# A change to a kernel

A Trainium2 kernel in Tile. Each change is traced through the code before it is run; then its result is given, and at the end why.

## The inputs

From the reference program:

~~~python
kernel_name = 'mk_adj_preln_d2_adj_128_641b36'
def setup_inputs(seed: int = 0):
    np.random.seed(seed)
    _w = jnp.asarray
    def _rec_inputs():
        import jax
        import jax.numpy as jnp
        _gk = jax.random.key(seed)
        x = -0.003407 + 1.001 * jax.random.normal(jax.random.fold_in(_gk, 1), (3327, 128), jnp.float32)
        _a = jax.random.bernoulli(jax.random.fold_in(_gk, 2), 0.00961827, (3327, 3327))
        _a = jnp.logical_or(_a, jnp.swapaxes(_a, -1, -2))
        _a = jnp.logical_or(_a, jnp.eye(3327, dtype=bool))
        _af = _a.astype(jnp.float32)
        _af = _af * jax.random.uniform(jax.random.fold_in(_gk, 3), (3327, 3327), jnp.float32, 0.05, 1)
        adj = _af
        return x, adj
    x, adj = _rec_inputs()
    def _L0_gnn_setup():
        import jax, jax.numpy as jnp
        import numpy as np
        N = 1024
        IN_DIM = 128
        OUT_DIM = 128
        HEADS = 4
        def _gatv2_head(x, A_shape, w1, w2, a, Wlin):
            x1 = x @ w1
            x2 = x @ w2
            E = jax.nn.leaky_relu(x1[:, None, :] + x2[None, :, :], negative_slope=0.01)
            s = E @ a
            s = jnp.tanh(s / 8.0) * 8.0
            s = jnp.exp(s) * A_shape
            s = s / jnp.sum(s, axis=-1, keepdims=True)
            out = s @ x @ Wlin.T
            return jax.nn.leaky_relu(out, negative_slope=0.01)
        key = jax.random.key(seed)
        ks = jax.random.split(key, 7)
        x = jax.random.normal(ks[0], (N, IN_DIM), dtype=jnp.float32)
        A_shape = jax.random.uniform(ks[1], (N, N), dtype=jnp.float32)
        w1 = jax.random.normal(ks[2], (HEADS, IN_DIM, OUT_DIM), dtype=jnp.float32)
        w2 = jax.random.normal(ks[3], (HEADS, IN_DIM, OUT_DIM), dtype=jnp.float32)
        a = jax.random.normal(ks[4], (HEADS, OUT_DIM), dtype=jnp.float32)
        Wlin = jax.random.normal(ks[5], (HEADS, OUT_DIM, IN_DIM), dtype=jnp.float32) * (1.0 / np.sqrt(IN_DIM))
        w = jax.random.normal(ks[6], (OUT_DIM * HEADS, OUT_DIM), dtype=jnp.float32)
        return {'x': x, 'A_shape': A_shape, 'w1': w1, 'w2': w2, 'a': a, 'Wlin': Wlin, 'w': w}
    _L0_gnn_all = _L0_gnn_setup()
    _L0_gnn_in = {k: v for k, v in _L0_gnn_all.items() if k in ('w1', 'w2', 'a', 'Wlin', 'w', )}
    del _L0_gnn_all
    def _L1_gnn_setup():
        import jax, jax.numpy as jnp
        import numpy as np
        N = 8192
        IN_DIM = 128
        OUT_DIM = 128
        EDGE_P = 0.002
        key = jax.random.key(seed)
        k1, k2, k3, k4 = jax.random.split(key, 4)
        H = jax.random.normal(k1, (N, IN_DIM), dtype=jnp.float32)
        A = (jax.random.uniform(k2, (N, N)) < EDGE_P).astype(jnp.float32)
        limit = np.sqrt(6.0 / (IN_DIM + OUT_DIM)).astype(np.float32)
        W = jax.random.uniform(k3, (OUT_DIM, IN_DIM), minval=-limit, maxval=limit, dtype=jnp.float32)
        bound = 1.0 / np.sqrt(IN_DIM)
        b = jax.random.uniform(k4, (OUT_DIM,), minval=-bound, maxval=bound, dtype=jnp.float32)
        return {'H': H, 'A': A, 'W': W, 'b': b}
    _L1_gnn_all = _L1_gnn_setup()
    _L1_gnn_in = {k: v for k, v in _L1_gnn_all.items() if k in ('W', 'b', )}
    del _L1_gnn_all
    return {
        "x": x,
        "adj": adj,
        "L0_gnn_w1": _L0_gnn_in["w1"],
        "L0_gnn_w2": _L0_gnn_in["w2"],
        "L0_gnn_a": _L0_gnn_in["a"],
        "L0_gnn_Wlin": _L0_gnn_in["Wlin"],
        "L0_gnn_w": _L0_gnn_in["w"],
        "L1_gnn_W": _L1_gnn_in["W"],
        "L1_gnn_b": _L1_gnn_in["b"],
    }
~~~

## The kernel

This version passes the check below. Parts that the changes do not touch are left out, as marked.

~~~python
from contextlib import ExitStack
import concourse.bass as bass
import concourse.tile as tile
from concourse import mybir
from concourse.bass import ds
from concourse.masks import make_identity
from concourse._compat import with_exitstack
F32 = mybir.dt.float32
AF = mybir.ActivationFunctionType
OP = mybir.AluOpType
AX = mybir.AxisListType
PSUM = bass.MemoryType.PSUM
P = 128
SLOPE = 0.01
CAP = 8.0
EPS = 1e-5
BANK = 512
def _inv_sqrt(nc, pool, out, v):
    shape = list(v.shape)
    root = pool.tile(shape, F32, name="is_root")
    nc.scalar.activation(root, v, AF.Sqrt)
    r = pool.tile(shape, F32, name="is_r")
    nc.vector.reciprocal(r, root)
    q = pool.tile(shape, F32, name="is_q")
    nc.vector.tensor_mul(q, r, r)
    nc.vector.tensor_mul(q, q, v)
    nc.vector.tensor_scalar(q, q, -0.5, 1.5, op0=OP.mult, op1=OP.add)
    nc.vector.tensor_mul(out, r, q)
def _norm_relu(nc, pool, out, x):
    _, nb, d = x.shape
    big = [P, nb, d]
    tot = pool.tile([P, nb], F32, name="ln_tot")
    nc.vector.tensor_reduce(tot, x, AX.X, OP.add)
    mean = pool.tile([P, nb], F32, name="ln_mean")
    nc.vector.tensor_scalar(mean, tot, 1.0 / d, None, op0=OP.mult)
    nc.vector.tensor_sub(out, x, mean[:, :, None].to_broadcast(big))
    sq = pool.tile(big, F32, name="ln_sq")
    nc.scalar.activation(sq, out, AF.Square)
    sqs = pool.tile([P, nb], F32, name="ln_sqs")
    nc.vector.tensor_reduce(sqs, sq, AX.X, OP.add)
    var = pool.tile([P, nb], F32, name="ln_var")
    nc.vector.tensor_scalar(var, sqs, 1.0 / d, EPS, op0=OP.mult, op1=OP.add)
    rstd = pool.tile([P, nb], F32, name="ln_rstd")
# ... lines 44 to 47 left out
SLOTS = 32
EXTRA = 40
HALF = 64
OVT = 3
FOUND = 2
FEAT = 64
BODY = 648
ROW = FEAT + BODY + FEAT
PROJ = 133
COLS = 645
WIDE = 712
WORK = 133
def _dense_layer0(tc, nc, x, adj, w1, w2, a, wlin, w, x_sb, ident):
    NP, D = x.shape
    H = w1.shape[0]
    NB = NP // P
    BIG = [P, NB, D]
    parts, at = [], 0
# ... lines 66 to 73 left out
    with ExitStack() as l0:
        res = l0.enter_context(tc.tile_pool(name="d_res", bufs=1))
        h_sb = res.tile(BIG, F32, name="d_h")
        hT = res.tile([P, NP], F32, name="d_hT")
        x2T = res.tile([P, H, NP], F32, name="d_x2T")
        w1_sb = res.tile([P, H, D], F32, name="d_w1")
        wlinT = res.tile([P, H, D], F32, name="d_wlinT")
        w_sb = res.tile([P, H, D], F32, name="d_w")
        aT = res.tile([P, H], F32, name="d_aT")
        lin = res.tile([P, H, P], F32, name="d_lin")
        sel = res.tile([P, H, 63], F32, name="d_sel")
        nc.scalar.dma_start(w1_sb, w1.rearrange("h k d -> k h d"))
        nc.scalar.dma_start(w_sb, w.rearrange("(h k) d -> k h d", k=P))
        with tc.tile_pool(name="d_pre", bufs=1) as pre, tc.tile_pool(
            name="d_pre_ps", bufs=4, space=PSUM
        ) as pre_ps:
            w2_sb = pre.tile([P, H, D], F32, name="d_w2")
            nc.scalar.dma_start(w2_sb, w2.rearrange("h k d -> k h d"))
            wlin_sb = pre.tile([P, H, D], F32, name="d_wlin")
            nc.scalar.dma_start(wlin_sb, wlin.rearrange("h o d -> o h d"))
            a_sb = pre.tile([H, D], F32, name="d_a")
            nc.scalar.dma_start(a_sb, a)
            pt = pre_ps.tile([P, H, P], F32, name="d_pre_t")
# ... lines 97 to 99 left out
            pt = pre_ps.tile([P, H, P], F32, name="d_pre_t")
# ... lines 101 to 106 left out
            for b0 in range(0, NB, 4):
                n = min(4, NB - b0)
                pt = pre_ps.tile([P, 4, P], F32, name="d_pre_t")
# ... lines 110 to 112 left out
                for h in range(H):
                    px = pre_ps.tile([P, BANK], F32, name="d_pre_x")
                    nc.tensor.matmul(px[:, :n * P], w2_sb[:, h, :], hT[:, b0 * P:(b0 + n) * P], start=True, stop=True)
                    nc.scalar.copy(x2T[:, h, b0 * P:(b0 + n) * P], px[:, :n * P])
        blk = l0.enter_context(tc.tile_pool(name="d_blk", bufs=1))
        rpool = l0.enter_context(tc.tile_pool(name="d_rpool", bufs=4))
        spool = l0.enter_context(tc.tile_pool(name="d_spool", bufs=2))
        tpool = l0.enter_context(tc.tile_pool(name="d_tpool", bufs=2))
        ps_sc = l0.enter_context(tc.tile_pool(name="d_ps_sc", bufs=2, space=PSUM))
        ps_tr = l0.enter_context(tc.tile_pool(name="d_ps_tr", bufs=1, space=PSUM))
        ps_acc = l0.enter_context(tc.tile_pool(name="d_ps_acc", bufs=1, space=PSUM))
        x_flat = x_sb.rearrange("p b d -> p (b d)")
        with tc.For_i(0, NB, 1) as ib:
            adjb = blk.tile([P, NP], F32, name="d_adjb")
            nc.sync.dma_start(adjb, adj[ds(ib * P, P), :])
            hTb = blk.tile([P, P], F32, name="d_hTb")
            nc.vector.tensor_copy(hTb, hT[:, ds(ib * P, P)])
            pu = ps_tr.tile([P, H, P], F32, name="d_tr")
            for h in range(H):
                nc.tensor.matmul(pu[:, h, :], w1_sb[:, h, :], hTb, start=True, stop=True)
            x1T = blk.tile([P, H, P], F32, name="d_x1T")
            nc.vector.tensor_copy(x1T, pu)
            pp = ps_acc.tile([P, P], F32, name="d_acc")
            for h in range(H):
                nc.tensor.matmul(pp[:, h:h + 1], x1T[:, h, :], aT[:, h:h + 1], start=True, stop=True)
            bias = blk.tile([P, H], F32, name="d_bias")
            nc.vector.tensor_scalar(bias, pp[:, :H], SLOPE / CAP, None, op0=OP.mult)
            outT = blk.tile([P, H, P], F32, name="d_outT")
            for h in range(H):
                s = spool.tile([P, NP], F32, name="d_s")
                for c0, width in parts:
                    chunks = [(o, min(BANK, width - o)) for o in range(0, width, BANK)]
                    ps = ps_sc.tile([P, 3, BANK], F32, name="d_ps")
                    for c, (o, n) in enumerate(chunks):
                        nc.tensor.matmul(ps[:, c, :n], lin[:, h, :], x2T[:, h, c0 + o:c0 + o + n], start=True, stop=False)
                    for m in range(32):
                        rs = []
                        for g in range(4):
                            r = rpool.tile([P, 3 * BANK - 256], F32, name="d_r")
# ... lines 152 to 171 left out
                tot = tpool.tile([P, 1], F32, name="d_tot")
                nc.vector.scalar_tensor_tensor(s, s, 1.0, adjb, op0=OP.mult, op1=OP.mult, accum_out=tot)
                inv = tpool.tile([P, 1], F32, name="d_inv")
                nc.vector.reciprocal(inv, tot)
                pa = ps_acc.tile([P, P], F32, name="d_acc")
                for j0 in range(0, NB, 4):
                    n = min(4, NB - j0)
                    pt = ps_tr.tile([P, 4, P], F32, name="d_tr")
                    for k in range(n):
                        nc.tensor.transpose(pt[:, k, :], s[:, (j0 + k) * P:(j0 + k + 1) * P], ident)
                    sT = tpool.tile([P, 4, P], F32, name="d_sT")
# ... lines 183 to 185 left out
                aggT = tpool.tile([P, P], F32, name="d_aggT")
                nc.vector.tensor_copy(aggT, pa)
                po = ps_tr.tile([P, 4, P], F32, name="d_tr")
                nc.tensor.matmul(po[:, 0, :], aggT, wlinT[:, h, :], start=True, stop=True)
                o1 = tpool.tile([P, P], F32, name="d_o1")
                nc.vector.tensor_scalar(o1, po[:, 0, :], inv, None, op0=OP.mult)
                o2 = tpool.tile([P, P], F32, name="d_o2")
                nc.vector.scalar_tensor_tensor(o2, o1, SLOPE, o1, op0=OP.mult, op1=OP.max)
                pq = ps_tr.tile([P, 4, P], F32, name="d_tr")
                nc.tensor.transpose(pq[:, 0, :], o2, ident)
                nc.vector.tensor_copy(outT[:, h, :], pq[:, 0, :])
            py = ps_acc.tile([P, P], F32, name="d_acc")
# ... lines 198 to 200 left out
def _sparse_layers(tc, nc, x, adj, w1, w2, a, wlin, w, gw, gb, gb_sb, gwT, x_sb, dinv, flag, ident, out):
    NP, D = x.shape
    H = w1.shape[0]
    NB = NP // P
    BIG = [P, NB, D]
    SEG = NP // 64
    NT = 32
    NG = 9
    WT = 8
    NW = NT // WT
    LATE = 1
    with ExitStack() as l0:
        res = l0.enter_context(tc.tile_pool(name="res", bufs=1))
        dram = l0.enter_context(tc.tile_pool(name="dram", bufs=1, space=bass.MemoryType.DRAM))
        tables = [dram.tile([(NP + 1) * ROW], F32, name=f"table{k}") for k in range(2)]
        hT_d = dram.tile([P, NP], F32, name="hT_d")
        xn_d = dram.tile([NP, D], F32, name="xn_d")
        part1_d = dram.tile([D, NP], F32, name="part1_d")
        part2_d = dram.tile([D, NP], F32, name="part2_d")
        NS = -(-NB // 4)
        TURN = NP * P + HALF
        AT_d = dram.tile([NB * TURN], F32, name="AT_d")
        w1_sb = res.tile([P, H, D], F32, name="w1_sb")
        wlinT = res.tile([P, H, D], F32, name="wlinT")
        w_sb = res.tile([P, H, D], F32, name="w_sb")
        sel = res.tile([P, H, 33], F32, name="sel")
        p_all = res.tile([P, NB, 2 * H], F32, name="p_all")
        code = res.tile([P, NP], mybir.dt.uint16, name="code")
        epos = res.tile([P, 2 * FOUND], F32, name="epos")
        rolled = res.tile([P, P], F32, name="rolled")
        tmask = res.tile([P, 16], F32, name="tmask")
        modsel = res.tile([P, P], F32, name="modsel")
        qmask = res.tile([P, 8], F32, name="qmask")
        hoff = res.tile([P, 2], F32, name="hoff")
        lower = res.tile([P, P], F32, name="lower")
        first = res.tile([P, 16], F32, name="first")
        rowid = res.tile([P, 1], F32, name="rowid")
        flags = res.tile([P, 2 * NB], F32, name="flags")
        pa = l0.enter_context(tc.tile_pool(name="pa", bufs=1))
        pb = l0.enter_context(tc.tile_pool(name="pb", bufs=2))
        pat = l0.enter_context(tc.tile_pool(name="pat", bufs=3))
        ph = l0.enter_context(tc.tile_pool(name="ph", bufs=2))
        pr = l0.enter_context(tc.tile_pool(name="pr", bufs=2))
        pv = l0.enter_context(tc.tile_pool(name="pv", bufs=1))
        pe_ = l0.enter_context(tc.tile_pool(name="pe", bufs=1))
        ps_tr = l0.enter_context(tc.tile_pool(name="ps_tr", bufs=2, space=PSUM))
        ps_z = l0.enter_context(tc.tile_pool(name="ps_z", bufs=2, space=PSUM))
        ps_s = l0.enter_context(tc.tile_pool(name="ps_s", bufs=1, space=PSUM))
        ps_a = l0.enter_context(tc.tile_pool(name="ps_a", bufs=1, space=PSUM))
        ones = pv.tile([P, D], F32, name="xn")
# ... lines 251 to 272 left out
        def bank():
            return ps_tr.tile([P, 4, P], F32, name="tr").rearrange("p a b -> p (a b)")
        def inv_root(y, v):
            n = v.shape[1]
            yi, vi = y.bitcast(mybir.dt.int32), v.bitcast(mybir.dt.int32)
            nc.vector.tensor_scalar(yi, vi, 1, None, op0=OP.arith_shift_right)
            nc.vector.tensor_scalar(yi, yi, -1.0, float(0x5F3759DF), op0=OP.mult, op1=OP.add)
            yield
            q = pb.tile([P, n], F32, name="q")
            for _ in range(3):
                nc.vector.tensor_mul(q, y, y)
                nc.vector.scalar_tensor_tensor(q, q, -0.5, v, op0=OP.mult, op1=OP.mult)
                nc.vector.scalar_tensor_tensor(y, q, 1.5, y, op0=OP.add, op1=OP.mult)
                yield
        def finished(b):
            return max(0, 4 * (b // 4) - 2)
        def load(b):
            blks[b].adjb = pa.tile([P, NP], F32, name="adjb")
            nc.sync.dma_start(blks[b].adjb, adj[b * P:(b + 1) * P, :])
        def prep(b, k):
            adjb = blks[b].adjb
            csum = pb.tile([P, 6], F32, name="csum")
            sums = [4]
            deg = pb.tile([P, 1], F32, name="deg")
            yield
            def tables_step(j0):
                n = min(4, NB - j0)
                pt = ps_tr.tile([P, 4, P], F32, name="tr")
                for q in range(n):
                    nc.tensor.transpose(pt[:, q, :], adjb[:, (j0 + q) * P:(j0 + q + 1) * P], ident)
                at = pat.tile([P, 4, P], F32, name="at") if b else blks[0].at[j0 // 4 % 4]
# ... lines 304 to 310 left out
            def known_step(j0, js, at):
# ... lines 312 to 316 left out
                if j0 == 0:
                    k.part1 = pb.tile([P, P], F32, name="part1", bufs=1)
# ... lines 319 to 324 left out
            def known_on():
                known[:] = [f for f in known if next(f, "end") != "end"]
            SOME = 8 + 4 * 32
            cand = pb.tile([P, 2, SOME + 4 * 32], F32, name="cand", bufs=1)
# ... lines 329 to 336 left out
            for sgm in range(64):
                if sgm % 32 == 0:
                    codes = pa.tile([P, 2, part], mybir.dt.uint16, name="codes")
                    for i in range(2):
# ... lines 341 to 344 left out
                        if lo < hi:
                            diag = pb.tile([P, P], F32, name="lq", bufs=1)[:, :hi - lo]
# ... lines 347 to 370 left out
            if b:
                k.hTb = pb.tile([P, P], F32, name="hTb")
# ... lines 373 to 377 left out
            lists = pb.tile([P, 64 + 51], F32, name="lists")
            k.lists = lists
            flat = cand[:, :, :SOME]
            def select(r):
                top = lists[:, 8 * r:8 * r + 8]
                of = cand[:, r % 2, :SOME] if r < 4 else flat
                nc.vector.max(top, of)
                yield
                if 8 * r + 8 < 2 * SLOTS + EXTRA:
                    nc.vector.match_replace(out=of, in_to_replace=top, in_values=of, imm_value=0.0)
                yield
            for r in range(SLOTS // 4):
                yield from select(r)
            lq = pb.tile([P, 4, 8, 16], F32, name="lq", bufs=1)
# ... lines 392 to 400 left out
            idx = pb.tile([P, NW, 16], mybir.dt.int32, name="idx")
# ... lines 402 to 407 left out
            dv = pb.tile([P, 3], F32, name="dv", bufs=4)
# ... lines 409 to 413 left out
            some = pb.tile([P, EXTRA], F32, name="some", bufs=1)
            cnt = pb.tile([P, 1], F32, name="cnt")
# ... lines 416 to 426 left out
            end = pb.tile([P, 1], F32, name="end")
            nc.vector.tensor_sub(end, ext[:, 40:41], cnt)
            yield
            lsum = pb.tile([P, 1], F32, name="lsum")
            nc.vector.tensor_reduce(lsum, lists[:, :64 + EXTRA], AX.X, OP.add)
            miss = pb.tile([P, 1], F32, name="miss")
# ... lines 433 to 436 left out
            oi = pb.tile([P, 2 * FOUND * P], F32, name="oi")
# ... lines 438 to 443 left out
            yield
            pm = bank()
            ex_ps = pm[:, :2 * OVT * 46].rearrange("p (t c) -> p t c", c=46)
            for c in range(2):
                for t in range(FOUND):
                    nc.tensor.matmul(ex_ps[:, OVT * c + t, :], oi[:, (FOUND * c + t) * P:(FOUND * c + t + 1) * P], ext[:, :46],
                                     start=True, stop=True)
                nc.tensor.matmul(ex_ps[:, OVT * c + FOUND, :], rolled if c else ident, ext[:, 5:51], start=True, stop=True)
            yield
            ex = pb.tile([P, 2 * OVT, 46], F32, name="ex")
            nc.scalar.copy(ex, ex_ps)
            yield
            found = ex.rearrange("p (c t) u -> p c t u", c=2)[:, :, :FOUND]
            rel = pb.tile([P, 2, FOUND], F32, name="rel")
            nc.vector.tensor_sub(rel, epos.rearrange("p (c t) -> p c t", c=2), found[:, :, :, 40])
            big = [P, 2 * FOUND, EXTRA]
            hit = pb.tile(big, F32, name="lq", bufs=1)
# ... lines 461 to 465 left out
            hits = pb.tile([P, 2 * FOUND], F32, name="hits")
            nc.vector.tensor_reduce(hits, hit, AX.X, OP.add)
            idxo = pb.tile([P, 2, FOUND], mybir.dt.int32, name="idxo")
            for c in range(2):
                nc.vector.tensor_scalar(idxo[:, c], hits[:, c * FOUND:(c + 1) * FOUND], -float(ROW), float(NP * ROW + FEAT * c),
                                        op0=OP.mult, op1=OP.add)
            k.idxo, k.ex = idxo, ex
            k.ready = True
            yield
            pm = bank()
            nc.tensor.matmul(pm, hTb, w1_sb.rearrange("p h d -> p (h d)"), start=True, stop=True)
            x1b = pb.tile([P, H * D], F32, name="x1b")
            nc.scalar.copy(x1b, pm)
            yield
            pm = bank()
            for h in range(H):
                nc.tensor.matmul(pm[:, h * P:(h + 1) * P], w1_sb[:, h, :], hTb, start=True, stop=True)
            x1n = pb.tile([P, H, P], F32, name="x1n")
            nc.scalar.activation(x1n, pm[:, :H * P].rearrange("p (h i) -> p h i", h=H), AF.Copy, scale=-1.0)
            pmx = pb.tile([P, 16, H], F32, name="pmx", bufs=1)
            nc.vector.tensor_tensor(pmx, tmask[:, :, None].to_broadcast([P, 16, H]),
                                    p_all[:, b, None, :H].to_broadcast([P, 16, H]), OP.mult)
            yield
            yield
            pm = bank()
            nc.tensor.matmul(pm[:, :16 * H], modsel, pmx.rearrange("p t h -> p (t h)"), start=True, stop=True)
            pex = pb.tile([P, 16, H], F32, name="pex")
            nc.scalar.copy(pex, pm[:, :16 * H].rearrange("p (t h) -> p t h", h=H))
            k.x1b, k.x1n, k.pex = x1b, x1n, pex
            yield
        def rows_in():
            state["turn"] += 1
            return pgs[state["turn"] % 4].tile([P, WT, WIDE], F32, name="g")
        def gather(b, hb, w):
            k = blks[b]
            tab = tables[b % 2].rearrange("(r u) -> r u", u=1)
            if w == NW:
                if b + hb == 0:
                    state["over"] = pe_.tile([P, OVT, WIDE], F32, name="ge")
                    nc.vector.memset(state["over"][HALF:, FOUND:], 0.0)
                g, n, at = state["over"], FOUND, k.idxo[:, hb]
                rows = b * P + HALF * hb
                c0, n0 = (0, FEAT + COLS) if hb == 0 else (FEAT, BODY + FEAT)
                nc.sync.dma_start(g[:HALF, FOUND, :n0], tables[b % 2][:NP * ROW].rearrange("(r c) -> r c", c=ROW)[rows:rows + HALF, c0:c0 + n0])
            else:
                g, n, at = rows_in(), WT, k.idx[:, w, WT * hb:WT * hb + WT]
            def one(t):
                lo, hi = (0, FEAT + COLS) if hb == 0 else (0, BODY + FEAT)
                if w < NW:
                    lo, hi = (8 * t, hi) if hb == 0 else (0, BODY + 8 * t + 8)
                return nc.gpsimd.indirect_dma_start(out=g[:, t, lo:hi], out_offset=None, in_=tab,
                                                    in_offset=bass.IndirectOffsetOnAxis(ap=at[:, t:t + 1], axis=0))
            queue.extend((k, hb, w, partial(one, t)) for t in range(n))
            k.g[hb, w] = g
        def weights(b):
            assert blks[b].turned
            tab, of = tables[b % 2], AT_d[b * TURN:(b + 1) * TURN]
            nc.sync.dma_start(tab[FEAT + BODY:FEAT + BODY + NP * ROW].rearrange("(p r c) -> p r c", p=P, c=ROW)[:, :, :2 * FEAT],
                              of[FEAT:].rearrange("(p r c) -> p r c", p=P, c=P))
            nc.sync.dma_start(tab[:FEAT].rearrange("(p c) -> p c", p=16), of[:FEAT].rearrange("(p c) -> p c", p=16))
        def stage_z(k, hb, m, slot, between):
            n = 4 * P if m < 8 else FOUND * P
            arrived(k, hb, m // 2)
            g = k.g[hb, m // 2]
            out = []
            for hp in range(2):
                z = ps_z.tile([P, 2, BANK], F32, name="z")
                r = pr.tile([P, 2, BANK], F32, name=f"r{hp}", bufs=3 - hp)
                for i in range(2):
                    h = 2 * hp + i
                    c0 = k.f0[hb] + PROJ + h * D
                    for q in range(n // P):
                        nc.tensor.matmul(z[:, i, q * P:(q + 1) * P], g[:, m % 2 * 4 + q, c0:c0 + D], ident,
                                         is_transpose=True, start=(q == 0 or m < 8), stop=(m < 8), skip_group_check=True)
                    if m == 8:
                        nc.tensor.matmul(z[:, i, n:n + P], g[:, FOUND, c0:c0 + D], ident,
                                         is_transpose=True, start=False, stop=False, skip_group_check=True)
                        nc.tensor.matmul(z[:, i, :n], k.x1b[:, h * D:(h + 1) * D], k.oi[:, hb * n:(hb + 1) * n],
                                         start=False, stop=True, skip_group_check=True)
                    if i == 0:
                        slot()
                slot()
                if m == 8:
                    nc.vector.tensor_tensor(r[:, :, n:n + HALF], z[:, :, n:n + HALF],
                                            k.x1n[:, 2 * hp:2 * hp + 2, HALF * hb:HALF * hb + HALF], OP.max)
                    nc.scalar.activation(r[:, :, :n], z[:, :, :n], AF.Relu)
                else:
                    r0 = HALF * hb + 32 * (m % 2)
                    nc.vector.tensor_tensor(r.rearrange("p h (i s) -> p h i s", s=16), z.rearrange("p h (i s) -> p h i s", s=16),
                                            k.x1n[:, 2 * hp:2 * hp + 2, r0:r0 + 32, None].to_broadcast([P, 2, 32, 16]), OP.max)
                out.append(r)
                if hp == 0:
                    between()
            return out
        def stage_r(k, hb, m, rs):
            n = 4 * P if m < 8 else FOUND * P + HALF
            at = m % 2
            if state["scores"] is None:
                state["scores"] = ps_s.tile([P, BANK], F32, name="s")
                nc.vector.memset(state["scores"], 0.0)
            k.s = state["scores"]
            if at == 0 and m < 8:
                k.held = rs
                return
            for at, r in ((0, k.held), (1, rs)) if at else ((0, rs),):
                for h in range(H):
                    nc.tensor.matmul(k.s[32 * h:32 * h + 2, :n], sel[:, h, 31 - at:33 - at], r[h // 2][:, h % 2, :n],
                                     start=(at == 0), stop=(at == 1 or m == 8))
        def finish(k, hb, w):
            g, s = k.g.pop((hb, w)), k.s
            f0 = k.f0[hb]
            nt, nk, nm = (WT, 4, 2) if w < NW else (OVT, OVT, 1)
            ssb = ph.tile([P, BANK], F32, name="ssb", bufs=1)
            nc.scalar.copy(ssb[:, :nk * P], s[:, :nk * P])
            if w < NW:
                wq = pb.tile([P, WT, 8], F32, name="wq")
                diag = bass.AP(g.tensor, g.offset + BODY * hb, [list(g.ap[0]), [WIDE + 8, 8], [1, 8]])
                nc.vector.tensor_tensor(wq, diag, qmask[:, None, :].to_broadcast([P, WT, 8]), OP.mult)
            yield
            yield
            pt = ps_tr.tile([P, 4, P], F32, name="tr")
            for q in range(nk):
                nc.tensor.transpose(pt[:, q, :], ssb[:, q * P:(q + 1) * P], ident)
            yield
            sc = pb.tile([P, WT, H], F32, name="sc")
            nc.vector.tensor_tensor(sc[:, :nt].rearrange("p (m k) h -> p m k h", m=nm),
                                    pt.rearrange("p k (h m) -> p m k h", m=32)[:, :nm, :nk],
                                    g[:, :, f0 + D:f0 + D + H].rearrange("p (m k) h -> p m k h", m=nm), OP.add)
            nc.vector.tensor_add(sc[:, :nt], sc[:, :nt], k.pex[:, 8 * hb:8 * hb + 8] if w < NW else
                                 k.ex[:, OVT * hb:OVT * hb + OVT, 42:42 + H])
            yield
            yield
            th = pb.tile([P, WT, H], F32, name="th")
            nc.scalar.activation(th[:, :nt], sc[:, :nt], AF.Tanh, scale=1.0 / CAP)
            pe = pb.tile([P, WT, H], F32, name="pe")
            nc.scalar.activation(pe[:, :nt], th[:, :nt], AF.Exp, scale=CAP)
            yield
            yield
            if w == 0:
                k.ag = ps_a.tile([P, 2, 256], F32, name="ag")
            ag = k.ag
            if w < NW:
                wt = pv.tile([P, WT, H, 8], F32, name="wt", bufs=2)
                nc.vector.tensor_tensor(wt, pe[:, :, :, None].to_broadcast([P, WT, H, 8]),
                                        wq[:, :, None, :].to_broadcast([P, WT, H, 8]), OP.mult)
                yield
                yield
                yield
                yield
                yield
                for t in range(WT):
                    u, cg = t // 4, t % 4
                    nc.tensor.matmul(ag[32 * cg:32 * cg + 32, u, :WORK], wt[:, t].rearrange("p h q -> p (h q)"),
                                     g[:, t, f0:f0 + WORK], start=(w == 0 and t < 4), stop=False, skip_group_check=True)
                allow("g")
                return
            am = pb.tile([P, OVT, HALF], F32, name="am", bufs=1)
            wo = pv.tile([P, OVT, 8, H, 8], F32, name="wo")
            for t in range(OVT):
                nc.vector.scalar_tensor_tensor(am[:, t, :], code[:, :HALF], k.ex[:, OVT * hb + t, 41:42], g[:, t, BODY * hb:BODY * hb + HALF],
                                               op0=OP.is_equal, op1=OP.mult)
                nc.vector.tensor_tensor(wo[:, t], pe[:, t, None, :, None].to_broadcast([P, 8, H, 8]),
# ... lines 628 to 632 left out
            yield
            for t in range(OVT):
                for u in range(2):
                    nc.tensor.matmul(ag[:, u, :WORK], wo[:, t, 4 * u:4 * u + 4].rearrange("p g h q -> p (g h q)"),
                                     g[:, t, f0:f0 + WORK], start=False, stop=(t == OVT - 1), skip_group_check=True)
            allow("ge")
            tails.append(close(k, hb))
        def close(k, hb):
            ag, b = k.ag, k.b
            yield
            rec = pv.tile([P, 2], F32, name="rec")
# ... lines 644 to 646 left out
            agn = pv.tile([P, 2, D], F32, name="agn")
            for u in range(2):
                nc.scalar.activation(agn[:, u, :], ag[:, u, :D], AF.Copy, scale=rec[:, u:u + 1])
            yield
            yield
            yield
            pt = ps_tr.tile([P, 4, P], F32, name="tr")
            for u in range(2):
                nc.tensor.transpose(pt[:, u, :], agn[:, u, :], ident)
            if hb == 0:
                k.agT = pv.tile([P, 16, H, 8], F32, name="agT")
# ... lines 658 to 662 left out
            po = ps_tr.tile([P, 4, P], F32, name="tr")
# ... lines 664 to 666 left out
            outT = pv.tile([P, H, P], F32, name="outT")
# ... lines 668 to 673 left out
            py = ps_tr.tile([P, 4, P], F32, name="tr")
# ... lines 675 to 677 left out
            xn = pv.tile([P, D], F32, name="xn")
            st = pb.tile([P, 1], F32, name="st")
# ... lines 680 to 683 left out
            two = pv.tile([P, 2, D], F32, name="agn")
# ... lines 685 to 689 left out
            pt = ps_tr.tile([P, 4, P], F32, name="tr")
# ... lines 691 to 694 left out
            rs = pb.tile([P, 2], F32, name="rs")
            yield from inv_root(rs, k.dv[:, :2])
            nc.vector.tensor_mul(dinv[:, b:b + 1], rs[:, 1:], k.dv[:, 2:])
            ph1 = ps_tr.tile([P, 4, P], F32, name="tr")
# ... lines 699 to 712 left out
        NCODE = 20
        NLIST = 42
        NPREP = 72
        SLOTP = 6 * 2 * NG
        AHEAD = 0.5
# ... lines 718 to 723 left out
        def advance(upto):
            for b in range(NB):
                while done[b] < NPREP and b * NPREP + done[b] < upto:
                    if next(preps[b], "end") == "end":
                        done[b] = NPREP
                    else:
                        done[b] += 1
                        assert done[b] < NPREP
# ... lines 732 to 745 left out
        def allow(kind):
            state[kind] += 1
        def issue():
            queue.popleft()[-1]()
        def trickle():
            while queue and (queue[0][0] is not None or blks[queue[0][1]].turned):
                issue()
        def arrived(k, hb, w):
            while any(q[0] is k and q[1:3] == (hb, w) for q in queue):
                issue()
        def slot():
            state["slot"] += 1
            t = state["slot"] / SLOTP
            for todo in (tails, ends):
                todo[:] = [f for f in todo if next(f, "end") != "end"]
            advance(NPREP * (1 + t + min(1.0, t) * AHEAD))
            fetch()
            trickle()
            if state["early"] is not None and next(state["early"], "end") == "end":
                state["early"] = None
        PIECE = 11
        PAIR = 2
        BEGUN = 12
        strips = {}
        early = {s: range(finished(4 * s), finished(4 * s) + BEGUN) for s in (1, 2, 3) if finished(4 * s) + BEGUN < NB - 3}
        def columns(v, part):
            at = 0
            while at < len(part):
                s, j = part[at]
                n = 1
                while n < 4 and at + n < len(part) and part[at + n] == (s, j + n):
                    n += 1
                for b in range(4 * s, min(4 * s + 4, NB)):
                    a0 = b * TURN + j * P * P
                    c0 = (b - 4 * s) * P
                    yield v[:, at:at + n, c0:c0 + P], AT_d[a0:a0 + n * P * P].rearrange("(j p i) -> p j i", p=P, i=P)
                at += n
        def strip(part):
            g = rows_in()
            v = g.rearrange("p t c -> p (t c)")[:, :PIECE * 4 * P].rearrange("p (j i) -> p j i", j=PIECE)
            for k, (to, of) in enumerate(columns(v, part)):
                eng = nc.scalar if k % 2 else nc.sync
                eng.dma_start(to, of)
            for at, key in enumerate(part):
                strips[key] = v[:, at]
        def begin():
# ... lines 792 to 795 left out
            thirds = pa.tile([P, NP], F32, name="adjb")[:, :3 * PAIR * BANK].rearrange("p (k j i) -> p k j i", k=3, j=PAIR)
            def bring(k):
                if k < len(pairs):
                    for to, of in columns(thirds[:, k % 3], pairs[k]):
                        nc.sync.dma_start(to, of)
# ... lines 801 to 805 left out
            for i, (s, j) in enumerate(work):
# ... lines 807 to 812 left out
                if j == early[s][-1]:
                    part2 = pv.tile([P, H, P], F32, name="outT").rearrange("p h i -> p (h i)")
# ... lines 815 to 818 left out
        def first_column(s):
            return early[s][-1] + 1 if s in early else finished(4 * s)
        def strip_in(s):
            n = min(4, NB - 4 * s)
            r0 = pr.tile([P, 2, BANK], F32, name="r0", bufs=3).rearrange("p k (b d) -> p k b d", b=4)[:, :, :n]
            r1 = pr.tile([P, 2, BANK], F32, name="r1").rearrange("p k (b d) -> p k b d", b=4)[:, :, :n]
            rows = slice(4 * s * P, (4 * s + n) * P)
            nc.sync.dma_start(r0[:, 0], xn_d[rows, :].rearrange("(b p) d -> p b d", p=P))
            if finished(4 * s):
                nc.sync.dma_start(r1[:, 0], part1_d[:, rows].rearrange("p (b i) -> p b i", b=n))
            if s in early:
                nc.sync.dma_start(r0[:, 1], part2_d[:, rows].rearrange("p (b i) -> p b i", b=n))
            return n, rows, r0, r1
        def strip_out(s, po, n, rows, r0, r1):
# ... lines 833 to 842 left out
            pt = ps_tr.tile([P, 4, P], F32, name="tr")
# ... lines 844 to 854 left out
        def layer1():
            ending, sums, ins = [], {}, {}
            for i, (s, j) in enumerate(work):
# ... lines 858 to 860 left out
                if s not in sums:
                    sums[s] = ps_z.tile([P, 2, BANK], F32, name="z")[:, 0]
# ... lines 863 to 877 left out
        with tc.tile_pool(name="pre", bufs=1) as pre, ExitStack() as images:
            lent = pe_.tile([P, OVT, WIDE], F32, name="ge").rearrange("p t c -> p (t c)")[:, :16 * P]
            blks[0].at = list(lent.rearrange("p (i k c) -> p i k c", i=4, k=4)[:, i] for i in range(4))
            lent = [pr.tile([P, 2, BANK], F32, name=name, bufs=3 - int(name[1])) for name in ("r0", "r1", "r0", "r1")]
# ... lines 882 to 885 left out
            cens = {lo: pre.tile([P, hi - lo, D], F32, name=f"cen{lo}") for lo, hi in spans if lo != 4}
            cens[4] = lent[0].rearrange("p k (b d) -> p (k b) d", d=D)
            turned = [lent[1][:, i] for i in range(2)]
            room = [images.enter_context(tc.tile_pool(name=f"image{i}", bufs=1)).tile(
# ... lines 890 to 896 left out
            rq3 = pre.tile([P, 8, 16], F32, name="rq3")
            nc.gpsimd.affine_select(rq3, ones[:, :1].to_broadcast([P, 8, 16]), [[-1, 8], [-8, 16]], OP.is_equal, 0.0,
                                    base=0, channel_multiplier=1)
            rq = pre.tile([P, 8], F32, name="rq")
            nc.vector.tensor_reduce(rq, rq3, AX.X, OP.add)
            nc.vector.tensor_copy(modsel.rearrange("p (q s) -> p q s", q=8), rq[:, :, None].to_broadcast([P, 8, 16]))
            mean = pre.tile([P, NB, 2], F32, name="mean")
            wa = pre.tile([P, 3 * H], F32, name="wa")
            zero = pre.tile([32, ROW // 4], F32, name="zero")
# ... lines 906 to 909 left out
            def norm(b0, n):
                st6 = pre.tile([P, n, 6], F32, name=f"st{b0}")
# ... lines 912 to 914 left out
                var = pre.tile([P, n], F32, name=f"var{b0}")
                nc.vector.tensor_scalar(var, mean[:, b0:b0 + n, 1], EPS, None, op0=OP.add)
                neg = pre.tile([P, n], F32, name=f"neg{b0}")
                nc.vector.tensor_scalar(neg, mean[:, b0:b0 + n, 0], -1.0, None, op0=OP.mult)
                rstd = pre.tile([P, n], F32, name=f"rstd{b0}")
# ... lines 920 to 928 left out
            def weights_of_scores():
                nc.vector.tensor_mul(prod, w2_sb, a_bc)
                nc.vector.tensor_reduce(wa[:, :H], prod, AX.X, OP.add)
                nc.vector.tensor_mul(prod, w1_sb, a_bc)
                nc.vector.tensor_reduce(wa[:, H:2 * H], prod, AX.X, OP.add)
                nc.vector.tensor_scalar(wa[:, 2 * H:], wa[:, H:2 * H], SLOPE, None, op0=OP.mult)
                nc.vector.tensor_scalar(wa[:, :H], wa[:, :H], SLOPE, None, op0=OP.mult)
            K = -(-NB // 4)
            imgs, hTs = {}, {}
            def features(i):
                b0, n = 4 * i, min(4, NB - 4 * i)
                img = room[i]
                nc.gpsimd.memset(img[:, :n, P + H:PROJ], 1.0)
                nc.gpsimd.memset(img[:, :, COLS:], 0.0)
                cen, rstd = normed.pop(b0)
                nc.vector.tensor_mul(img[:, :n, :P], cen, rstd[:, :, None].to_broadcast([P, n, D]))
                imgs[i] = img
            def turn(i):
                b0, n = 4 * i, min(4, NB - 4 * i)
                pt = ps_s.tile([P, BANK], F32, name="s")
                for k in range(n):
                    nc.tensor.transpose(pt[:, k * P:(k + 1) * P], imgs[i][:, k, :P], ident)
                hTs[i] = turned[i % 2]
                nc.scalar.copy(hTs[i][:, :n * P], pt[:, :n * P])
                nc.scalar.dma_start(hT_d[:, b0 * P:(b0 + n) * P], hTs[i][:, :n * P])
            def store(i, t):
                b0, n = 4 * i, min(4, NB - 4 * i)
                nc.sync.dma_start(tables[t][b0 * P * ROW:(b0 + n) * P * ROW].rearrange("(b p c) -> p b c", p=P, c=ROW)[:, :, FEAT:FEAT + BODY],
                                  imgs[i][:, :n, :])
            def products(i):
# ... lines 959 to 961 left out
                for k0 in range(0, n, 2):
                    pz = ps_z.tile([P, 2, BANK], F32, name="z")
# ... lines 964 to 967 left out
                px = ps_a.tile([P, 2, 256], F32, name="ag")[:, 0, :12 * H].rearrange("p (k c) -> p k c", k=4)
# ... lines 969 to 977 left out
            a_sb = pre.tile([H, D], F32, name="a_sb")
            nc.sync.dma_start(a_sb, a)
            gw_sb = pre.tile([P, D], F32, name="gw_sb")
# ... lines 981 to 983 left out
            def turn_parameters():
                aT = pre.tile([P, H], F32, name="aT")
                pt = ps_z.tile([P, 2, BANK], F32, name="z")[:, 0].rearrange("p (h i) -> p h i", h=H)
# ... lines 987 to 989 left out
                pt = ps_z.tile([P, 2, BANK], F32, name="z")[:, 0].rearrange("p (h i) -> p h i", h=H)
# ... lines 991 to 996 left out
            with tc.manual_schedule():
                normed = {}
                def norms():
                    lo, hi = spans.pop(0)
                    cen, rstd = norm(lo, hi - lo)
                    for b0 in range(lo, hi, 4):
                        part = slice(b0 - lo, min(b0 + 4, hi) - lo)
                        normed[b0] = cen[:, part], rstd[:, part]
                def ahead(n):
                    while len(made) < min(n, K):
                        made.append(features(len(made)))
# ... lines 1008 to 1013 left out
                blks[0].hTb = pb.tile([P, P], F32, name="hTb")
# ... lines 1015 to 1038 left out
        pgs = [l0.enter_context(tc.tile_pool(name=f"pg{i}", bufs=1)) for i in range(4)]
# ... lines 1040 to 1045 left out
            def scores(i):
                if 0 <= i < n:
                    b, hb, m = groups[i]
                    stage_r(blks[b], hb, m, rs.pop(i))
                    if m % 2 or m == NG - 1:
                        ends.append(finish(blks[b], hb, m // 2))
                    slot()
# ... lines 1053 to 1072 left out
def _dense_layer1(tc, nc, adj, gb_sb, gwT, x_sb, dinv, ident, out):
    NP = adj.shape[0]
    NB = NP // P
    D = gwT.shape[1]
    BIG = [P, NB, D]
    with ExitStack() as l1:
        res = l1.enter_context(tc.tile_pool(name="res1", bufs=1))
        apool = l1.enter_context(tc.tile_pool(name="apool", bufs=3))
        tpool = l1.enter_context(tc.tile_pool(name="tpool1", bufs=4))
        ps_t = l1.enter_context(tc.tile_pool(name="ps_t", bufs=4, space=PSUM))
        ps_o = l1.enter_context(tc.tile_pool(name="ps_o", bufs=2, space=PSUM))
        h1 = res.tile(BIG, F32, name="h1")
        _norm_relu(nc, res, h1, x_sb)
        hw = res.tile(BIG, F32, name="hw")
        for b0 in range(0, NB, 4):
            n = min(4, NB - b0)
            pt = ps_t.tile([P, 4, P], F32, name="pt")
            for k in range(n):
                nc.tensor.transpose(pt[:, k, :], h1[:, b0 + k, :], ident)
            h1T = tpool.tile([P, 4, P], F32, name="tT")
            nc.scalar.copy(h1T[:, :n, :], pt[:, :n, :])
            for k in range(n):
                po = ps_o.tile([P, D], F32, name="po")
# ... lines 1096 to 1098 left out
        for ib in range(NB):
            adjb = apool.tile([P, NP], F32, name="adj1")
            nc.sync.dma_start(adjb, adj[ib * P:(ib + 1) * P, :])
            po = ps_o.tile([P, D], F32, name="po")
            for j0 in range(0, NB, 4):
                n = min(4, NB - j0)
                pt = ps_t.tile([P, 4, P], F32, name="pt")
                for k in range(n):
                    nc.tensor.transpose(pt[:, k, :], adjb[:, (j0 + k) * P:(j0 + k + 1) * P], ident)
                aT1 = tpool.tile([P, 4, P], F32, name="tT")
# ... lines 1109 to 1114 left out
            t = tpool.tile([P, D], F32, name="t")
            nc.vector.tensor_add(t, po, hw[:, ib, :])
            t2 = tpool.tile([P, D], F32, name="t2")
            nc.scalar.activation(t2, t, AF.Relu, scale=dinv[:, ib:ib + 1])
            y = tpool.tile([P, D], F32, name="y")
# ... lines 1120 to 1135 left out
):
    nc = tc.nc
    NP, D = x.shape
    NB = NP // P
    BIG = [P, NB, D]
    const = ctx.enter_context(tc.tile_pool(name="const", bufs=1))
    ident = const.tile([P, P], F32, name="ident")
    make_identity(nc, ident)
    x_sb = const.tile(BIG, F32, name="x_sb")
    dinv = const.tile([P, NB], F32, name="dinv")
    flag = const.tile([P, 1], F32, name="flag")
    gwT = const.tile([P, D], F32, name="gwT")
    gb_sb = const.tile([P, D], F32, name="gb_sb")
    _sparse_layers(tc, nc, x, adj, w1, w2, a, wlin, w, gw, gb, gb_sb, gwT, x_sb, dinv, flag, ident, out)
    with tc.tile_pool(name="chk", bufs=1) as chk, tc.tile_pool(name="chk_ps", bufs=1, space=PSUM) as chk_ps:
        one = chk.tile([P, 1], F32, name="one")
        nc.vector.memset(one, 1.0)
        pf = chk_ps.tile([1, 1], F32, name="chk_f")
        nc.tensor.matmul(pf, flag, one, start=True, stop=True)
        missed = chk.tile([1, 1], mybir.dt.int32, name="missed")
# ... lines 1156 to 1160 left out
_N, _D = 3327, 128
_NPAD = 3328
def kernel(x, adj, L0_gnn_w1, L0_gnn_w2, L0_gnn_a, L0_gnn_Wlin, L0_gnn_w, L1_gnn_W, L1_gnn_b):
# ... lines 1164 to 1179 left out
    for name, v in given.items():
        v = _np.ascontiguousarray(v)
        arrays[f"in_{name}_dram"] = v
        args.append(nc.dram_tensor(f"in_{name}_dram", v.shape, mybir.dt.from_np(v.dtype), kind="ExternalInput").ap())
    args.append(nc.dram_tensor("out_0_dram", (_NPAD, _D), F32, kind="ExternalOutput").ap())
# ... lines 1185 to 1189 left out
~~~

## The check

Each version is built for the chip and then run in the instruction-level simulator with its race detector on. The run must end, and the outputs must be finite and agree with the reference within bounds. A version can fail by a data race, a semaphore race, a deadlock, NaN or inf, wrong values, a read of memory that it has not written, or a refusal by the build. The simulator fills memory that was never written with NaN and refuses most reads of bytes that still belong to an earlier tile. Tile gives a tile its slot at its first write; tiles of one tag take their slots in the order in which the code first writes them, while other ready work may be reordered; a deadlock over slots is found when the kernel is built.

## Change 1, to the kernel above

~~~diff
--- before.py
+++ after.py
@@ -482,16 +482,10 @@
                 nc.tensor.matmul(pm[:, h * P:(h + 1) * P], w1_sb[:, h, :], hTb, start=True, stop=True)
             x1n = pb.tile([P, H, P], F32, name="x1n")
             nc.scalar.activation(x1n, pm[:, :H * P].rearrange("p (h i) -> p h i", h=H), AF.Copy, scale=-1.0)
-            pmx = pb.tile([P, 16, H], F32, name="pmx", bufs=1)
+            pmx = pb.tile([P, 16, H], F32, name="pmx")
             nc.vector.tensor_tensor(pmx, tmask[:, :, None].to_broadcast([P, 16, H]),
                                     p_all[:, b, None, :H].to_broadcast([P, 16, H]), OP.mult)
-            yield
-            yield
-            pm = bank()
-            nc.tensor.matmul(pm[:, :16 * H], modsel, pmx.rearrange("p t h -> p (t h)"), start=True, stop=True)
-            pex = pb.tile([P, 16, H], F32, name="pex")
-            nc.scalar.copy(pex, pm[:, :16 * H].rearrange("p (t h) -> p t h", h=H))
-            k.x1b, k.x1n, k.pex = x1b, x1n, pex
+            k.x1b, k.x1n, k.pmx = x1b, x1n, pmx
             yield
         def rows_in():
             state["turn"] += 1
@@ -585,18 +579,21 @@
             yield
             pt = ps_tr.tile([P, 4, P], F32, name="tr")
             for q in range(nk):
-                nc.tensor.transpose(pt[:, q, :], ssb[:, q * P:(q + 1) * P], ident)
-            yield
-            sc = pb.tile([P, WT, H], F32, name="sc")
-            nc.vector.tensor_tensor(sc[:, :nt].rearrange("p (m k) h -> p m k h", m=nm),
-                                    pt.rearrange("p k (h m) -> p m k h", m=32)[:, :nm, :nk],
-                                    g[:, :, f0 + D:f0 + D + H].rearrange("p (m k) h -> p m k h", m=nm), OP.add)
-            nc.vector.tensor_add(sc[:, :nt], sc[:, :nt], k.pex[:, 8 * hb:8 * hb + 8] if w < NW else
-                                 k.ex[:, OVT * hb:OVT * hb + OVT, 42:42 + H])
+                nc.tensor.matmul(pt[:, q, :], ssb[:, q * P:(q + 1) * P], ident, is_transpose=True, start=(q == 0), stop=False,
+                                 skip_group_check=True)
+            sc = pt.rearrange("p k (h m) -> p m k h", m=32)[:, :nm, :nk]
+            parts = [(ident, g[:, :nt, f0 + D:f0 + D + H])]
+            if w < NW:
+                parts.append((modsel, k.pmx[:, 8 * hb:8 * hb + 8]))
+            else:
+                parts.append((ident, k.ex[:, OVT * hb:OVT * hb + OVT, 42:42 + H]))
+            for at, (by, term) in enumerate(parts):
+                nc.tensor.matmul(sc, by, term.rearrange("p (m k) h -> p m k h", m=nm), start=False, stop=(at == 1), skip_group_check=True)
+            yield
             yield
             yield
             th = pb.tile([P, WT, H], F32, name="th")
-            nc.scalar.activation(th[:, :nt], sc[:, :nt], AF.Tanh, scale=1.0 / CAP)
+            nc.scalar.activation(th[:, :nt].rearrange("p (m k) h -> p m k h", m=nm), sc, AF.Tanh, scale=1.0 / CAP)
             pe = pb.tile([P, WT, H], F32, name="pe")
             nc.scalar.activation(pe[:, :nt], th[:, :nt], AF.Exp, scale=CAP)
             yield
~~~

### Trace

1. The diff, hunk by hunk.
 - Hunk 1, `prep`: `pmx` loses `bufs=1` and takes the default of pool `pb`, 2. Two yields, one `bank()` (tag `tr`, `ps_tr`, 2 bufs), the `modsel` matmul, tile `pex` and its ScalarE copy go. `k.pex` becomes `k.pmx`.
 - Hunk 2, `finish`: the `nk` transposes into `pt` become matmuls with `is_transpose=True`, `start=(q == 0)`, `stop=False`. SBUF tile `sc` and two VectorE adds go. Two matmuls accumulate into a strided view of `pt`. Three yields now stand between the last write of `pt` and `Tanh`, which reads PSUM.

2. Algebra for `w < NW`. Here `nt, nk, nm` is 8, 4, 2. `pt` is [128, 4, 128], 2048 bytes per partition, one bank. The view `"p k (h m) -> p m k h"` with m=32 gives strides 1 for m, 128 for k, 32 for h; cut to [128, 2, 4, 4]. First element (0,0,0) is column 0; a middle one (1,2,1) is 256+32+1=289; the last (1,3,3) is 384+96+1=481. The term `g[:, :8, f0+D:f0+D+4]` viewed as `(m k)` puts t=4m+k at the same place, as the removed add did. The second term is `k.pmx[:, 8*hb:8*hb+8]` through `modsel`. The removed path computed `modsel` against all 16 entries and then took the same eight. Slicing the moving operand before the product gives the same columns. The sum is equal.

3. Algebra for `w == NW`: 3, 3, 1. Three transposes fill columns 0..383. The view is [128, 1, 3, 4], last column 256+96=352. The terms are `g[:, :3, ...]` and `k.ex[:, 3*hb:3*hb+3, 42:46]`, width 4, both through `ident`. Column group k=3 is neither written nor read. `ident` as stationary operand gives ident.T @ term, the term itself.

4. Do the accumulating matmuls add to the transposed scores, or overwrite them? The Trainium skill's PSUM page says a first matmul clears the written bits of the whole bank on its quadrants, and a later one without the flag overwrites where clear and adds where set. q=0 clears and writes columns 0..127; q=1 finds 128..255 clear and overwrites, likewise to q=3. The page exempts bf16 and fp8 transposes from setting bits but says an fp32 transpose did set them; `ssb` is F32. The two matmuls have `start=False` and meet set bits at every viewed column, so both add. A start flag on each transpose would only have erased earlier bits; only q=0 carries it. This closes on numbers.

5. Does one NaN now spread? An elementwise add kept a bad partition to itself, whereas an identity matmul multiplies every partition by 0 or 1 and sums. So all 128 partitions of the terms must be written and finite. For `w < NW`, `one(t)` gathers all partitions from column `lo` to `hi`. For hb=0, lo is 8t, at most 56, and hi is 709; for hb=1, lo is 0 and hi is at least 720, which the slice of 712 clips. Score columns begin at `f0 + 128`, inside either range for a base 0 or 64. In the overflow tile, t=0 and 1 are gathered, t=2 has a DMA on partitions 0..63 and `memset(state["over"][HALF:, FOUND:], 0.0)` on 64..127. The `ag` matmuls already contract the same columns of `g` (`f0:f0 + WORK`, 133 wide) over all partitions. `ex` is a full copy of `ex_ps`, whose six products each have 128 output rows. `pmx` is written on all partitions by one `tensor_tensor`. No unwritten partition is found.

6. Is each operand legal? Stationary operands `ident` and `modsel` are [128, 128] F32 in SBUF; moving terms are SBUF with N=32 or 12; the output is F32 in one bank. Outputs have three free dimensions, as the moving views have. ScalarE may read PSUM, and `th[:, :nt]` reshaped has the shape of `sc`. The transpose-then-accumulate form with `skip_group_check=True` is the one printed in `stage_z` at m=8 for z. Its small steps cost speed, per the PSUM page, not values.

7. `pmx` lifetime: prep of block b writes it, `finish` of block b reads it through eight sub-passes, four per half. With two slots, block b+2 reuses block b's. `advance` runs to 72*(1.5+t) after the first block, so prep of b+2 ends near t=b+1.5, while groups of block b are issued up to about t=b+1. The last non-overflow `finish` of b is started a few slots before that block's end. One buffer would have blocked, because block b+1 is prepared while b is read; two buffers close it. VectorE writes, TensorE reads, ordered by Tile's dependencies.

8. Names: `k.pex` had one printed reader, now rewritten. `k.pmx` is set before the last yield of `prep`, earlier than `k.pex` was. `done[b] < NPREP` tolerates fewer steps, since exhaustion sets 72. Lines 718 to 745 are partly left out and are not guessed at.

9. Space: `pb` loses `pex` (2 × 256 B) and `sc` (2 × 128 B) and gains 256 B for the second `pmx`. It shrinks.

10. PSUM slots: `pt` has two `tr` buffers and now lives from slot T to `Tanh` at T+3, against T+1 before. Could two later `tr` tiles be written meanwhile, the second waiting for `pt` while a ScalarE reader of it precedes `Tanh` in order? In the steady state `advance` makes 72 steps per 108 slots, two steps per three slots. The steps with `x1b` and `x1n` are adjacent and each takes a `bank()` read by ScalarE, so they could both fall in the window. `close` adds further `tr` tiles.
 `Tanh` itself depends only on `pt`, all of whose writers precede those tiles on TensorE, so it is ready and may be placed ahead of the ScalarE copies where ready work is reordered. A strict program order would make a cycle only on that alignment. The lines that open the main loop (1040 to 1045) and place `close`'s yields are left out, so the cycle cannot be shown; one `bank()` per block was also removed. It remains a possible risk.

11. Bank conflict: ScalarE reads `pt` after the last TensorE write, a true dependency on the same tile, and later users of the bank wait for its release. No unordered pair appears.

12. Weighing: values, written bits, lifetimes of `pmx` and legality close. The riskiest new access is the ScalarE `Tanh` of `pt` three yields after its accumulation; `Tanh` needs nothing beyond the `stop=(at == 1)` matmul. A slot cycle on `tr` is the only remaining candidate, possible and not established. The forecast is a pass.

Verdict before the run: it passes the check (chance of passing: 66 in 100).

### Result

The version deadlocked.

~~~text
DeadlockException: Deadlock detected!
Tile tr_32368 (needed by I-32369, InstMatmult from kernel.py::673) is waiting for a slot of tag 'tr' (without tag= or offset=, a tile's tag is its name) of pool 'ps_tr' (bufs=2); all of that tag's slots are held by tr_32156, tr_32355.
Tile g_32466 (needed by I-32469, InstDMACopy from kernel.py::510) is waiting for a slot of tag 'g' (without tag= or offset=, a tile's tag is its name) of pool 'pg1' (bufs=1); all of that tag's slots are held by g_31900.
If the tiles on a line above must be live at the same time, raise bufs= for their tag or give some of them another tag.
  line 1182, in kernel: with _tile.TileContext(nc) as tc:
~~~

## Trying a fix

Step 10 found this: `pt` keeps its `tr` slot over three yields. The message's `tr_32368` is, likely, `close`'s `py`, starved by `tr_32355`, likely such a `pt`, and the older `tr_32156`; `g_32466` is stuck behind them. `Tanh` must follow the accumulation within one step.

~~~diff
--- before.py
+++ after.py
@@ -590,9 +590,9 @@
             for at, (by, term) in enumerate(parts):
                 nc.tensor.matmul(sc, by, term.rearrange("p (m k) h -> p m k h", m=nm), start=False, stop=(at == 1), skip_group_check=True)
-            yield
-            yield
-            yield
             th = pb.tile([P, WT, H], F32, name="th")
             nc.scalar.activation(th[:, :nt].rearrange("p (m k) h -> p m k h", m=nm), sc, AF.Tanh, scale=1.0 / CAP)
+            yield
+            yield
+            yield
             pe = pb.tile([P, WT, H], F32, name="pe")
             nc.scalar.activation(pe[:, :nt], th[:, :nt], AF.Exp, scale=CAP)
~~~

With `Tanh` in the step that fills `pt`, no other `tr` tile is written between its first write and its last reader, so its slot frees even while another tile holds the second. The three yields move behind it, leaving later steps in place. `th` lives three yields longer in its two slots, and but for the last two, finishes come at least 6 slots apart. Left-out `tr` users, moved by the shorter `prep`, remain the risk; a pass is likelier. Chance of passing: 80 in 100.

The patched version passed the check.

The run bears out that reading `pt` in its filling step removes the deadlock; which tiles held the slots rested on left-out lines and stays unproven. The three-yield `pt` may as well be the older `tr_32156`, and the `ex_ps` bank of `prep`, which is copied one yield after its matmuls, is another possible holder. The patch cures the fault, keeps both accumulations, and gives up the gap between accumulation and `Tanh`. That finishes "come at least 6 slots apart" also leans on left-out lines: the printed `stage_z` and `scores` show five calls per group. The patched version was not run on a chip.

## Why change 1 failed

The message gives the deciding rule: a tile waits while every slot of its tag is held, and `ps_tr` has two. Before the change, the first VectorE add, into SBUF tile `sc`, read `pt` one yield after the transposes, so its slot did not wait for `Tanh`. The change made `Tanh` its last reader, two steps later than that add.

On a chip. The build stops while the instructions are being ordered, so no program exists and nothing reaches a chip.

The trace in hindsight. Step 10 found the right tag and window, then discounted them. It said `Tanh` "is ready and may be placed ahead of the ScalarE copies where ready work is reordered", and treated that freedom as an escape. Reordering is not promised, and tiles of one tag are still first written in code order.

Step 10 was also wrong that strict program order would make a cycle "only on that alignment" of the `x1b` and `x1n` steps. Each of their banks is read in the step that fills it, so in code order they can pass one after the other through the second slot. A cycle needs that slot held over a yield as well, and the printed `ex_ps` bank is held so.

The printed code gave enough to weigh the risk higher: `slot()` steps `tails`, `ends` and `advance` together, and `close` has five printed requests on the same tag (`pt` twice, `po`, `py` and `ph1`). Against those, the hold on `pt` rose from one yield to three with no slot added.

Step 12 misjudged it again, with "`Tanh` needs nothing beyond the `stop=(at == 1)` matmul": the question was also who needs the slot that `Tanh` releases. Reading `pt` in its filling step, as the patched version does, would have settled that question without any reliance on reordering.

Step 5 has a wrong number that did not matter: for hb=1 and `w < NW`, `BODY + 8 * t + 8` runs from 656 to 712, so `hi` is never 720 and nothing is clipped. The score columns still lie inside the gathered range, so its conclusion stands.

To carry over. When a change moves the last read of a pooled tile across more yields of interleaved generators, count the tiles of that tag that can be live at once in those steps, those of the other generators included, against `bufs`, and do not count on reordering to free the slot.
